# A change to a kernel

A Trainium2 kernel in raw Bass. Each change is traced through the code before it is run; then its result is given, and at the end why.

## The inputs

From the reference program:

~~~python
kernel_name = 'mk_seq_preln_d4_jaxref_r8_4e0b3b'
~~~

The reference program's inputs, by name, type and shape:

~~~text
L0_attn_x: float32 [16, 512, 128]
L0_attn_qkv_w: float32 [128, 384]
L0_attn_qkv_b: float32 [384]
L0_attn_out_w: float32 [128, 128]
L0_attn_out_b: float32 [128]
L0_attn_norm1_w: float32 [128]
L0_attn_norm2_w: float32 [128]
L0_attn_mlp_w1: float32 [128, 512]
L0_attn_mlp_b1: float32 [512]
L0_attn_mlp_w2: float32 [512, 128]
L0_attn_mlp_b2: float32 [128]
L0_ffn_W_r: float32 [128, 128]
L0_ffn_W_k: float32 [128, 128]
L0_ffn_W_v: float32 [128, 128]
L0_ffn_mu_r: float32 [128]
L0_ffn_mu_k: float32 [128]
L1_attn_Wq: float32 [128, 16, 64]
L1_attn_Wkv_down: float32 [128, 32]
L1_attn_Wk_up: float32 [32, 16, 64]
L1_attn_Wv_up: float32 [32, 16, 64]
L1_attn_Wout: float32 [16, 64, 128]
L1_ffn_router_w0: float32 [128, 32]
L1_ffn_wg0: float32 [32, 128, 64]
L1_ffn_wu0: float32 [32, 128, 64]
L1_ffn_wd0: float32 [32, 64, 128]
L1_ffn_router_w1: float32 [128, 32]
L1_ffn_wg1: float32 [32, 128, 64]
L1_ffn_wu1: float32 [32, 128, 64]
L1_ffn_wd1: float32 [32, 64, 128]
L2_attn_Wq: float32 [128, 128]
L2_attn_bq: float32 [128]
L2_attn_Wk: float32 [128, 128]
L2_attn_bk: float32 [128]
L2_attn_Wv: float32 [128, 128]
L2_attn_bv: float32 [128]
L2_attn_Wo: float32 [128, 128]
L2_attn_bo: float32 [128]
L2_ffn_router_w: float32 [8, 128]
L2_ffn_expert_weights: float32 [8, 128, 128]
L3_attn_norm_w: float32 [128]
L3_attn_in_proj_w: float32 [772, 128]
L3_attn_conv_w: float32 [512, 4]
L3_attn_conv_b: float32 [512]
L3_attn_dt_bias: float32 [4]
L3_attn_A_log: float32 [4]
L3_attn_D_param: float32 [4]
L3_attn_gate_w: float32 [256]
L3_attn_out_proj_w: float32 [128, 256]
L3_ffn_gamma1: float32 [128]
L3_ffn_Wq: float32 [128, 128]
L3_ffn_bq: float32 [128]
L3_ffn_Wdown: float32 [128, 64]
L3_ffn_bdown: float32 [64]
L3_ffn_Wup: float32 [64, 256]
L3_ffn_bup: float32 [256]
L3_ffn_Wo: float32 [128, 128]
L3_ffn_bo: float32 [128]
L3_ffn_gamma2: float32 [128]
L3_ffn_Wg: float32 [128, 8]
L3_ffn_bg: float32 [8]
L3_ffn_We: float32 [8, 128, 128]
~~~

## The kernel

This version passes the check below. Parts that the changes do not touch are left out, as marked.

~~~python
from contextlib import ExitStack
import numpy as np
import concourse.bass as bass
from concourse import mybir
ALU = mybir.AluOpType
ACT = mybir.ActivationFunctionType
AX = mybir.AxisListType.X
F32 = mybir.dt.float32
BF16 = mybir.dt.bfloat16
U32 = mybir.dt.uint32
I32 = mybir.dt.int32
SEQS, T, D = 16, 512, 128
TAPS = 4
PAD = TAPS - 1
# ... lines 15 to 38 left out
def program(nc, dram, x_in, out, sorted_x, sorted_y, kept_x, routes, returns, starts):
    with ExitStack() as ctx:
# ... lines 41 to 56 left out
        F = pair_sb("f", [P, PAD + T])
# ... lines 58 to 74 left out
        def cut(q, at, *shape):
            n = int(np.prod(shape))
            assert at + n <= 7168
            v = arena[q][:, at:at + n]
            names = " ".join("abc"[:len(shape)])
            kw = {k: s for k, s in zip("abc", shape)}
            return v.rearrange(f"p ({names}) -> p {names}", **kw) if len(shape) > 1 else v
        twin = [ctx.enter_context(nc.psum_tensor(f"twin{i}", [P, 2, 512], F32)) for i in range(4)]
        bank = [twin[i // 2][:, i % 2] for i in range(8)]
        def pb(q, b):
            return bank[4 * q + b]
        def pb3(q, b, n=4):
            return bank[4 * q + b].rearrange("p (t d) -> p t d", t=n)
# ... lines 88 to 95 left out
                if len(self) == len(pool_of_signals):
                    pool_of_signals.append(ctx.enter_context(nc.semaphore(f"signal{len(self)}")))
                self[name] = pool_of_signals[len(self)]
                return self[name]
        setup = {name: ctx.enter_context(nc.semaphore(name)) for name in ("weights_loaded", "absorbed", "exp_a", "zeros",
                                                                          "fronts_clear")}
        loaded_first = [name for name in dram if name not in EXPERTS_ONLY]
        with nc.Block() as block:
            @block.sync
            def _(sp):
                for name in loaded_first:
                    sp.dma_start(W[name], dram[name]).then_inc(setup["weights_loaded"], 16)
                sp.wait_ge(setup["weights_loaded"], 16 * len(loaded_first))
            @block.gpsimd
            def _(pool):
                pool.memset(minus_half[:], -0.5)
                pool.memset(zeros[:], 0.0).then_inc(setup["zeros"], 1)
                for q in PAIR:
                    pool.memset(normed[q], 0.0)
                for q in PAIR:
                    pool.memset(VA[q][:], 1.0)
                    pool.memset(F[q][:], 0.0)
            @block.tensor
            def _(pe):
                pe.wait_ge(setup["weights_loaded"], 16 * len(loaded_first))
                for h in range(H):
                    o, c = HD1 * (h % 2), h // 2
                    last = pe.matmul(bank[h % 2][:, (h // 2) * LAT:(h // 2 + 1) * LAT], W["l1_wq_t"][o:o + HD1, c],
                                     W["l1_wk_t"][o:o + HD1, c], start=True, stop=True)
                for h in range(H):
                    o, c, g, j = HD1 * (h % 2), h // 2, h // HG, h % HG
                    last = pe.matmul(bank[2 + h % 2][LAT * j:LAT * (j + 1), g * P:(g + 1) * P],
                                     W["l1_wv_t"][o:o + HD1, c], W["l1_wout"][o:o + HD1, c],
                                     start=True, stop=True)
                last.then_inc(setup["absorbed"], 1)
            @block.vector
            def _(dve):
                dve.wait_ge(setup["absorbed"], 1)
                aq = absorbed_q[:].rearrange("p g (k two c) -> p two (g k) c", k=2, two=2)
                for par in range(2):
                    dve.tensor_copy(aq[:, par], bank[par][:, 0:8 * LAT].rearrange("p (h c) -> p h c", c=LAT))
                for j in range(HG):
                    of_head = slice(LAT * j, LAT * (j + 1))
                    dve.tensor_copy(absorbed_o[of_head], bank[2 + j % 2][of_head].rearrange("p (g d) -> p g d", g=HG))
                dve.tensor_scalar(one_minus_mu[:], W["l0f_mu"], -1.0, 1.0, ALU.mult, ALU.add)
                dve.tensor_tensor(taps_in[:], W["l3_cw"], W["l3_win"][:, DI:DI + 4 * P].unsqueeze(1).broadcast_to(
                    [P, TAPS, 4 * P]), ALU.mult)
                dve.wait_ge(setup["exp_a"], 1)
                dve.tensor_scalar(neg_a[:], neg_a[:], -1.0, None, ALU.mult)
            @block.scalar
            def _(act):
                act.wait_ge(setup["weights_loaded"], 16 * len(loaded_first))
                act.activation(neg_a[:], W["l3_alog"], ACT.Exp).then_inc(setup["exp_a"], 1)
                act.wait_ge(setup["zeros"], 1)
                for rows in sorted_x:
                    fronts = rows[0:NE1 * REGION].rearrange("(e r) d -> e r d", r=REGION)[:, 0:BLOCK]
                    act.dma_start(fronts.rearrange("e (p i) d -> p e (i d)", i=2),
                                  zeros[:].unsqueeze(1).broadcast_to([P, NE1, 2 * D])
                                  ).then_inc(setup["fronts_clear"], 16)
        l0_k4 = [cut(q, 0, HG, T) for q in PAIR]
        l0_q4 = [cut(q, 2048, HG, T) for q in PAIR]
        l0_kcs = [cut(q, 4096, NT, 2, P) for q in PAIR]
        l0_qcs = [cut(q, 5120, 2, T) for q in PAIR]
        l0_st = [cut(q, 6144, (NT - 1) * 2 * (H * (DH + 1) + 24)).rearrange("p (c s d) -> p c s d", c=NT - 1, s=2)
                 for q in PAIR]
        l0_spare = [got[q][:].rearrange("p n d -> p (n d)") for q in PAIR]
        l0_q = [l0_spare[q][:, 1536:2048] for q in PAIR]
        l0_pt = [ring[:, 2 * n:2 * n + 2] for n in range(3)] + [
            l0_spare[q][:, 512:1536].rearrange("p (e t) -> p e t", e=2) for q in PAIR]
        l0_inv = [HR[n][:].rearrange("p t d -> p (t d)") for n in range(2)]
        l0_tmp = [HR[q][:].rearrange("p t d -> p (t d)")[:, 0:2 * H * (DH + 1)].rearrange("p (s c) -> p s c", s=2)
                  for q in PAIR]
        l0_y = [[B[q][:].rearrange("p t d -> p (t d)"), cut(q, 4096, T), cut(q, 4608, T), l0_q[q]] for q in PAIR]
        VAT = [VA[q][:, 0:NT * H * (DH + 1)].rearrange("p (t h c) -> p t h c", t=NT, h=H) for q in PAIR]
        l0_gelu = [cut(q, 0, 4, T) for q in PAIR]
        at_q = [cut(q, 0, HG, T) for q in PAIR]
        at_lat = [cut(q, 2048, T) for q in PAIR]
        at_lv = [cut(q, 2560, NT, LAT) for q in PAIR]
        at_rows = [cut(1, 5760 + 256 * n, 256).bitcast(BF16) for n in range(2)]
        at_split = [cut(n, 6272, 256).bitcast(BF16).rearrange("p (i j r) -> p i j r", i=NT, j=HG) for n in range(2)]
# ... lines 176 to 182 stand in the diff
        at_kq = [(B[q][:].rearrange("p t d -> p (t d)"), HR[q][:].rearrange("p t d -> p (t d)")) for q in PAIR]
        at_pt["l2"] = ([cut(q, 4768, 2, T) for q in PAIR] + [ring[:, 2 * n:2 * n + 2] for n in range(3)])
        at_shift = [cut(q, 5792, NT, HG, LAT) for q in PAIR]
        at_y = [[t[q][:].rearrange("p t d -> p (t d)") for t in (A, B, HR)] + [cut(q, 6656, T)] for q in PAIR]
        mo_lg = [cut(q, 0, 8, NE1) for q in PAIR]
        mo_ex = [cut(q, 256, 8, NE1) for q in PAIR]
        mo_m8 = [cut(q, 512, 8, 8) for q in PAIR]
        mo_i8 = [cut(q, 576, 8, 8) for q in PAIR]
        mo_if = [cut(q, 640, 8, 8) for q in PAIR]
        mo_w = [cut(q, 704, 4, 8) for q in PAIR]
        mo_c = [cut(q, 736, 8, NE1) for q in PAIR]
        mo_t = [cut(q, 992, 8, NE1) for q in PAIR]
        mo_c3 = [cut(q, 1248, 8 * 48) for q in PAIR]
        mo_ct = [cut(q, 1632, 512) for q in PAIR]
        mo_ones = [cut(q, 1248, 128).bitcast(BF16).rearrange("p (t c) -> p t c", t=NT) for q in PAIR]
        mo_rank = [cut(q, 1632, NT, GROUPS * NE1) for q in PAIR]
        mo_fb = [cut(q, 2656, 2, T) for q in PAIR]
        ma_xc = [cut(q, 0, 4, T) for q in PAIR]
        ma_xt = [cut(q, 2048, NT, DI) for q in PAIR]
        ma_bt = [cut(q, 3072, NT, P) for q in PAIR]
        ma_xd = [cut(q, 3584, NT, DI) for q in PAIR]
        ma_z = [cut(q, 4608, NT, DI) for q in PAIR]
        ma_y = [cut(q, 5632, NT, DI) for q in PAIR]
        ma_sm = [cut(q, 6656, 16, 16) for q in PAIR]
        ma_tmp = [cut(q, 6912, DI) for q in PAIR]
        ht_q = [cut(q, 0, NT, D) for q in PAIR]
        ht_pr = [cut(q, 512, 2048) for q in PAIR]
        ht_pool = [[cut(q, 4736, 2048), ring[:].rearrange("p a t -> p (a t)")[:, 0:2048]] for q in PAIR]
        ht_kv = [cut(q, 4224, 2, 2 * D) for q in PAIR]
        ht_sc = [cut(q, 2560, NT, H, H) for q in PAIR]
        ht_o = [cut(q, 3584, NT, D) for q in PAIR]
        ht_sm = [cut(q, 4096, 2, NT * H) for q in PAIR]
        ht_dt = [cut(q, 4224, T) for q in PAIR]
        ex_in = [t[q][:].rearrange("p t d -> p (t d)") for t in (A, B, HR) for q in PAIR]
        ex_wd = [cut(g, 0, NE1 * P) for g in range(GROUPS)]
        ex_out = [cut(0, 4096 + T * i, T) for i in range(3)]
        ex_w = [cut(1, 4096 + T * i, 2, 2 * P) for i in range(3)]
        ex_turned = [cut(1, 5632 + T * i, T) for i in range(2)]
        ex_silu = [cut(1, 6656 + 2 * P * i, 2 * P) for i in range(2)]
        flat = ring[:].rearrange("p a t -> p (a t)")
        ex_h = [flat[:, 2 * P * i:2 * P * (i + 1)] for i in range(2)]
        ex_routes = flat[:, 512:1280].rearrange("p (s c) -> p s c", s=SEQS)
        ex_back = flat[:, 1280:1792].rearrange("p (s c) -> p s c", s=SEQS)
        ex_one = flat[:, 1792:2304].rearrange("p (n e) -> p n e", e=NE1)
        ex_tab = [flat[:, 2304 + 64 * i:2368 + 64 * i].rearrange("p (g e) -> p g e", g=GROUPS) for i in range(8)]
        ex_start = flat[:, 2816:2820].rearrange("p (v g) -> p v g", v=2)
        ex_start_i = flat[:, 2820:2824].bitcast(I32)
        ex_delta = flat[:, 2832:2896].rearrange("p (g e) -> p g e", g=GROUPS)
        ex_found = flat[:, 2896:2912]
        ident, ident_b = W["ident"], W["ident_b"]
        LN = ("ln", 1e-5)
        norms_of_layer = [[LN, ("rms", 1e-6, D), ("rms", 1e-6, D)], [LN], [LN], [LN], [LN], [LN],
                          [LN, ("rms", 1e-5, D), ("rms", 1e-5, DI)], [LN, ("rms", 1e-6, D), ("rms", 1e-6, D)]]
        def clear_signals():
            numbers = sorted(s.num for s in pool_of_signals)
            assert numbers == list(range(numbers[0], numbers[-1] + 1)), numbers
            nc.vector.sem_clear(range(numbers[0], numbers[-1] + 1))
            nc.all_engine_barrier()
        def forget(pool, *signals):
            for signal in signals:
                pool.dma_reset(range(signal.num, signal.num + 1))
        def send_rows(pool, sg):
            for q in PAIR:
                for n in range(SLOTS_OF_SEQ):
                    r = n % (NT * GROUPS)
                    pool.indirect_dma_start(sorted_x[r % GROUPS],
                                            bass.IndirectOffsetOnAxis(ap=slot_of[:, q, n:n + 1], axis=0),
                                            normed[q][:, r // GROUPS], None).then_inc(sg["m_sent"], 16)
        def fetch_rows(pool, sg, numbers):
            for m in numbers:
                q, n = divmod(m, SLOTS_OF_SEQ)
                pool.indirect_dma_start(got[q][:, n], None, sorted_y,
                                        bass.IndirectOffsetOnAxis(ap=back[:, q, n:n + 1].bitcast(U32), axis=0)
                                        ).then_inc(sg["m_got"], 16)
        for first, last in PARTS:
            if first == L1_EXPERTS + 1:
                sg = Signals()
                with nc.Block(no_gpsimd_drain=True) as block:
                    @block.sync
                    def _(sp):
# ... lines 263 to 322 left out
                    def _(pe):
                        def turn_rows(u):
# ... lines 325 to 327 left out
                            for n in range(NT):
                                i = pe.transpose(bank[u % 2][:, P * n:P * (n + 1)], ex_in[u % AHEAD][:, P * n:P * (n + 1)],
                                                 ident)
                            i.then_inc(sg["e_turn"], 1)
                        def gate_and_up(u):
# ... lines 333 to 336 left out
                            for part in range(2):
                                for b in range(2):
                                    i = pe.matmul(bank[2 + u % 2][HID * b:HID * (b + 1), BLOCK * part:BLOCK * (part + 1)],
# ... lines 340 to 362 left out
                    def _(act):
                        for u in range(UNITS + 1):
                            if u < UNITS:
# ... lines 366 to 368 left out
                                act.activation(ex_turned[u % 2], bank[u % 2], ACT.Copy).then_inc(sg["e_turned"], 1)
                            if u >= 1:
# ... lines 371 to 374 left out
                                act.activation(ex_silu[v % 2], bank[2 + v % 2][:, 0:BLOCK], ACT.Silu
                                               ).then_inc(sg["e_silu"], 1)
                    @block.vector
                    def _(dve):
# ... lines 379 to 431 left out
                        for u in range(UNITS + 1):
                            if u < UNITS:
# ... lines 434 to 437 left out
                                dve.tensor_tensor(ex_h[u % 2], ex_silu[u % 2], bank[2 + u % 2][:, BLOCK:2 * BLOCK],
# ... lines 439 to 450 left out
            with nc.Fori(0, SEQS // 2) as pair:
                sg = Signals()
                with nc.Block(no_gpsimd_drain=True) as block:
# ... lines 454 to 493 left out
                    def _(pool):
# ... lines 495 to 508 left out
                        def l1_masks():
# ... lines 510 to 528 left out
                            for c in range(-2, QUARTETS + 1):
                                split(c + 1)
                                for u in range(STEPS_OF):
                                    mask("l1", c, u)
                        def l2_masks():
# ... lines 534 to 537 left out
                            for c in range(QUARTETS):
                                for u in range(STEPS_OF):
                                    mask("l2", c, u)
# ... lines 541 to 593 left out
                    def _(dve):
# ... lines 595 to 628 left out
                        def twin_attention(tag, beside):
                            def maxima(c, u):
# ... lines 631 to 634 left out
                                for e in range(2):
                                    j = 2 * (u % 2) + e
                                    at = 0
                                    for i in TILES_OF[u // 2]:
                                        w = P * (i + 1)
                                        into = at_nmax[c % 4][:, i, j:j + 1] if tag == "l1" else at_shift[c % 2][
# ... lines 641 to 646 left out
                            def divide(c):
# ... lines 648 to 651 left out
                                if tag == "l1":
                                    dve.wait_ge(sg["l1_values"], 3 * (c + 1))
                                    dve.tensor_tensor(at_y[q][g], bank[6], at_inv[tag], ALU.mult).then_inc(sg["l1_y"], 1)
                                else:
                                    dve.tensor_tensor(at_y[q][g], at_y[q][g], at_inv[tag], ALU.mult).then_inc(sg["l2_y"], 1)
                            def shift(c):
# ... lines 658 to 661 left out
                                dve.tensor_tensor(at_q4[q][:, g], at_q4[q][:, g], bank[7],
                                                  ALU.add).then_inc(sg["l2_shifted"], 1)
                            for c in range(-2, QUARTETS + 1):
                                for u in range(STEPS_OF):
                                    maxima(c + 2, u)
                                    beside(c, u)
                                    if tag == "l2" and u == 1:
                                        shift(c + 1)
                                    if u == (2 if tag == "l1" else 3):
                                        divide(c - 1)
                        def l0_attention():
# ... lines 673 to 710 left out
                            def take_states(q):
                                for c in range(NT - 1):
                                    dve.wait_ge(sg["l0_state_mm"], (NT - 1) * q + c + 1)
                                    s_ps = bank[STATE_BANK[q][c]][:, 0:2 * H * (DH + 1)].rearrange("p (s c) -> p s c", s=2)
# ... lines 715 to 755 left out
                        def l0_channel_mix():
                            for q in PAIR:
                                layernorm_apply(q, "c_a")
                            for q in PAIR:
                                dve.wait_ge(sg["c_f"], q + 1)
                                for s in range(2):
                                    done(dve.tensor_scalar(l0_qcs[q][:, s], F[q][:, PAD - 1:PAD - 1 + T], one_minus_mu[:, s:s + 1], None,
                                                           ALU.mult))
                                    dve.scalar_tensor_tensor(l0_qcs[q][:, s], F[q][:, PAD:], W["l0f_mu"][:, s:s + 1],
# ... lines 765 to 775 left out
                        def l1_attention():
                            for q in PAIR:
                                layernorm_apply(q, "l1_a")
                            def take_latents(q):
                                dve.wait_ge(sg["l1_lat_mm"], q + 1)
                                dve.tensor_copy(at_lat[q], bank[7 - q]).then_inc(sg["l1_lat"], 1)
                            def take_latent_values(q):
                                dve.wait_ge(sg["l1_lv_mm"], q + 1)
                                dve.tensor_copy(at_lv[q], bank[4 + 3 * q][:, 0:NT * LAT].rearrange(
# ... lines 785 to 792 left out
                            twin_attention("l1", beside)
# ... lines 794 to 885 left out
                        def l2_attention():
# ... lines 887 to 905 left out
                            twin_attention("l2", beside)
# ... lines 907 to 912 left out
                        def gated_input(q, e, k, tag, used):
# ... lines 914 to 916 left out
                            dve.tensor_tensor(mo_fb[q][:, e % 2], F[q][:, PAD:], pb(q, 1 + e % 2),
# ... lines 918 to 1159 left out
                    def _(act):
                        top = [0]
                        def to_f(q, wait, n, ready, scale=1.0, b=0):
                            act.wait_ge(sg[wait], n)
                            act.activation(F[q][:, PAD:], pb(q, b), ACT.Copy, scale=scale).then_inc(sg[ready], 1)
                        def twin_attention(tag, beside):
                            act.preload_act_table_set("natural_log_exp_and_others")
                            def exponents(c, u):
# ... lines 1168 to 1174 left out
                                act.activation(at_pt[tag][n % len(at_pt[tag])][:, :, 0:w],
                                               twin[SLOT["scores_t", c, u] % 3][:, :, 0:w],
                                               ACT.Exp, scale=1.0 if tag == "l1" else DH ** -0.5).then_inc(sg[tag + "_exp"], 1)
                            def take_values(c):
# ... lines 1179 to 1182 left out
                                act.activation(at_y[q][g], bank[6], ACT.Copy).then_inc(sg["l2_taken"], 1)
                            def invert(c):
# ... lines 1185 to 1189 left out
                                act.activation(at_inv[tag], bank[7], ACT.Ln).then_inc(sg[tag + "_log"], 1)
                                act.wait_ge(sg[tag + "_log"], c + 1)
                                act.activation(at_inv[tag], at_inv[tag], ACT.Exp, scale=-1.0).then_inc(sg[tag + "_inverse"], 1)
                            def take_max_rows(c):
# ... lines 1194 to 1196 left out
                                act.activation(at_rows[c % 2], bank[7].bitcast(BF16)[:, 0:T],
                                               ACT.Copy).then_inc(sg["l1_max_rows"], 1)
                            for c in range(-2, QUARTETS + 1):
                                for u in range(STEPS_OF):
                                    exponents(c, u)
                                    beside(c, u)
                                    if tag == "l1" and u == 1:
                                        invert(c - 1)
                                    if tag == "l1" and u == 2:
                                        take_max_rows(c + 1)
                                    if tag == "l2" and u == 1:
                                        take_values(c - 1)
                                    if tag == "l2" and u == 2:
# ... lines 1210 to 1215 left out
                        def l0_attention():
# ... lines 1217 to 1223 left out
                            def take_rows(n):
                                q, j, s = n // 8, n % 8 // 2, n % 2
                                act.wait_ge(sg["l0_rows_mm"], n + 1)
                                act.activation((l0_k4, l0_q4)[s][q][:, j], bank[ROWS_BANK[q][n % 2]], ACT.Relu,
                                               bias=W["l0_b4"][:, HG * s + j:HG * s + j + 1]).then_inc(sg["l0_rows"], 1)
                            def invert(c):
# ... lines 1230 to 1232 left out
                                act.activation(l0_inv[c % 2], bank[6 + c % 2], ACT.Ln, bias=W["l0_eps"][:, 0:1]
# ... lines 1234 to 1239 left out
                            for c in range(QUARTETS + 2):
# ... lines 1241 to 1243 left out
                                if 1 <= c < QUARTETS + 1:
                                    act.wait_ge(sg["l0_av"], c)
                                    act.activation(l0_y[(c - 1) // HG][(c - 1) % HG], bank[4 + (c - 1) % 2], ACT.Copy
# ... lines 1247 to 1265 left out
                        def l1_attention():
                            def take_turned(q):
                                act.wait_ge(sg["l1_turn"], q + 1)
                                act.activation(F[q][:, PAD:], bank[6 + q], ACT.Copy).then_inc(sg["l1_f"], 1)
                            def take_queries(n):
                                act.wait_ge(sg["l1_q_mm"], n + 1)
                                act.activation(at_q[n // HG][:, n % HG], bank[QUERY_BANK[n]], ACT.Copy,
# ... lines 1273 to 1281 left out
                            twin_attention("l1", beside)
# ... lines 1283 to 1287 left out
                        def l2_attention():
# ... lines 1289 to 1304 left out
                            twin_attention("l2", beside)
# ... lines 1306 to 1375 left out
                    def _(pe):
# ... lines 1377 to 1381 left out
                        def tokens_by(q, b, w, width):
                            for t in range(NT):
                                i = pe.matmul(pb(q, b)[:, t * width:(t + 1) * width],
                                              F[q][:, PAD + t * P:PAD + (t + 1) * P], w, start=True, stop=True)
                            return i
                        def twin_attention(tag, row_sets, of_value, beside):
# ... lines 1388 to 1398 left out
                            def scores(c, u):
                                if not 0 <= c < QUARTETS:
                                    return
                                if tag == "l2" and u == 0:
                                    pe.wait_ge(sg[f"l2_rows{c // HG}{c % HG}"], 16 * 2 * HG)
                                if tag == "l1" and u == 0:
                                    pe.wait_ge(sg["l1_q"], c + 1)
                                    pe.wait_ge(sg["l1_lat"], c // HG + 1)
                                if (tag, c, u) == ("l1", 0, 2):
                                    pe.wait_ge(sg["l1_lv"], 1)
                                if (tag, c, u) == ("l1", 0, 4):
                                    pe.wait_ge(sg["l1_q"], 4)
                                keys, queries = row_sets(c)
                                s = slot("scores", c, u)
                                at = 0
                                for i in TILES_OF[u // 2]:
                                    w = P * (i + 1)
                                    for e in range(2):
                                        r = rows_of(2 * (u % 2) + e)
                                        last = pe.matmul(s[:, e, at:at + w], queries[r, P * i:P * (i + 1)], keys[r, 0:w],
                                                         start=(at == 0), stop=True, skip_group_check=True)
                                    at += w
                                last.then_inc(sg[tag + "_scores"], 1)
                            def scores_t(c, u):
                                if not 0 <= c < QUARTETS:
                                    return
                                keys, queries = row_sets(c)
                                if tag == "l2" and u == 0:
                                    pe.wait_ge(sg["l2_shifted"], c + 1)
                                s = slot("scores_t", c, u)
                                at = 0
                                for m in KEYS_OF[u // 2]:
                                    w = T - P * m
                                    for e in range(2):
                                        r = rows_of(2 * (1 - u % 2) + e)
                                        last = pe.matmul(s[:, e, at:at + w], keys[r, P * m:P * (m + 1)], queries[r, P * m:T],
                                                         start=(at == 0), stop=(tag == "l2"), skip_group_check=True)
                                    at += w
                                if tag == "l1":
                                    if u == 0:
                                        pe.wait_ge(sg["l1_max_rows"], c + 1)
                                    at = 0
                                    for m in KEYS_OF[u // 2]:
                                        w = T - P * m
                                        for e in range(2):
                                            r = rows_of(2 * (1 - u % 2) + e)
                                            last = pe.matmul(s[:, e, at:at + w], W["ones_b"][r], at_rows[c % 2][r, P * m:T],
                                                             start=False, stop=True, skip_group_check=True)
                                        at += w
                                last.then_inc(sg[tag + "_scores_t"], 1)
                            def weigh(c, b, into, weights):
                                at = 0
                                for m in KEYS_OF[b]:
                                    w = T - P * m
                                    for j in range(HG):
                                        n = STEPS_OF * c + 2 * b + 1 - j // 2
                                        last = pe.matmul(bank[into][rows_of(j), P * m:T], weights(m, j),
                                                         at_pt[tag][n % len(at_pt[tag])][:, j % 2, at:at + w],
                                                         start=(m == 0), stop=(m == NT - 1), skip_group_check=True)
                                    at += w
                                return last
                            def sums(c, b):
                                if not 0 <= c < QUARTETS:
                                    return
                                pe.wait_ge(sg["l1_masked"], STEPS_OF * c + 2 * b + 2)
                                if b == 0:
                                    pe.wait_ge(sg["l1_max_rows"], min(c + 2, QUARTETS))
                                    if c >= 1:
                                        pe.wait_ge(sg["l1_log"], c)
                                last = weigh(c, b, 7, lambda m, j: W["ones"][:, 0:LAT])
                                if b == 2:
                                    last.then_inc(sg["l1_sums"], 1)
                            def values(c, b):
                                if not 0 <= c < QUARTETS:
                                    return
                                q, g = divmod(c, HG)
                                pe.wait_ge(sg[tag + "_masked"], STEPS_OF * c + 2 * b + 2)
                                if b == 0 and c >= 1:
                                    pe.wait_ge(sg["l1_y" if tag == "l1" else "l2_taken"], c)
                                if (tag, c, b) == ("l1", 0, 0):
                                    pe.wait_ge(sg["l1_q"], QUARTETS)
                                weigh(c, b, 6, lambda m, j: of_value(q, m, HG * g + j)).then_inc(sg[tag + "_values"], 1)
                            def turn_max(c):
                                if not 0 <= c < QUARTETS:
# ... lines 1483 to 1489 stand in the diff
                                        last = pe.transpose(bank[7].bitcast(BF16)[:, P * i:P * (i + 1)],
                                                            at_split[c % 2][:, i].rearrange("p j r -> p (j r)"), ident_b)
                                else:
                                    pe.wait_ge(sg["l2_max"], STEPS_OF * (c + 1))
                                    for i in range(NT):
                                        last = pe.transpose(bank[7][:, P * i:P * (i + 1)],
                                                            at_shift[c % 2][:, i].rearrange("p j r -> p (j r)"), ident)
                                last.then_inc(sg[tag + "_max_turned"], 1)
                            def spread_sums(c):
                                if not 0 <= c < QUARTETS:
                                    return
                                q, g = divmod(c, HG)
                                pe.wait_ge(sg["l2_taken"], c + 1)
                                pe.wait_ge(sg["l2_shifted"], min(c + 3, QUARTETS))
                                pe.matmul(bank[7], W["sel_sum"], at_y[q][g], start=True, stop=True
                                          ).then_inc(sg["l2_sums"], 1)
                            for c in range(-2, QUARTETS + 1):
                                for u in range(STEPS_OF):
                                    scores_t(c, u)
                                    scores(c + 2, u)
                                    beside(c, u)
                                    if tag == "l1":
                                        if u == 0:
                                            values(c - 1, 1)
                                        elif u == 1:
                                            sums(c - 1, 2)
                                        elif u == 2:
                                            turn_max(c + 1)
                                            values(c - 1, 2)
                                        elif u == 3:
                                            sums(c, 0)
                                        elif u == 4:
                                            values(c, 0)
                                        else:
                                            sums(c, 1)
                                    elif u == 0:
                                        values(c - 1, 1)
                                    elif u == 1:
                                        turn_max(c + 1)
                                        values(c - 1, 2)
                                    elif u == 2:
                                        spread_sums(c - 1)
                                    elif u == 4:
                                        values(c, 0)
                        def l0_attention():
                            for q in PAIR:
                                turn(q, B[q], "l0_b", q + 1, "l0_turn")
                            for q in PAIR:
                                pe.wait_ge(sg["l0_f"], q + 1)
                                pe.matmul(pb(q, 0), W["l0_wqkv"][:, 0:D], F[q][:, PAD:], start=True,
                                          stop=True).then_inc(sg["l0_q_mm"], 1)
                                for half in range(2):
                                    for u in range(2):
                                        t = 2 * half + u
                                        i = pe.matmul(pb(q, 2 + half)[:, u * 2 * D:(u + 1) * 2 * D],
                                                      F[q][:, PAD + t * P:PAD + (t + 1) * P], W["l0_wqkv"][:, D:3 * D],
                                                      start=True, stop=True)
                                    i.then_inc(sg["l0_kv_mm"], 1)
                            def rows_of(g):
                                return slice(LAT * g, LAT * (g + 1))
                            def project_rows(n):
                                q, j, s = n // 8, n % 8 // 2, n % 2
                                if n < 8:
                                    pe.wait_ge(sg["l0_f"], 2)
                                if n % 8 >= 2:
                                    pe.wait_ge(sg["l0_rows"], n - 1)
                                pe.matmul(bank[ROWS_BANK[q][n % 2]], W[("l0_wk4", "l0_wq4")[s]][:, j], F[q][:, PAD:],
                                          start=True, stop=True).then_inc(sg["l0_rows_mm"], 1)
                            def scores(n):
                                c4, half = divmod(n, 2)
                                q, j = divmod(c4, HG)
                                if half == 0:
                                    pe.wait_ge(sg["l0_rows"], 16 if q else 8)
                                if n == 1:
                                    pe.wait_ge(sg["l0_kcs"], 1)
                                if n >= 2:
                                    pe.wait_ge(sg["l0_probt"], n - 1)
                                for c in range(NT):
                                    tok = slice(P * c, P * (c + 1))
                                    for e in range(2):
                                        r = rows_of(2 * half + e)
                                        i = pe.matmul(twin[n % 2][:, e, tok], l0_k4[q][r, j, tok], l0_q4[q][r, j, tok],
                                                      start=(c == 0), stop=True, skip_group_check=True)
                                i.then_inc(sg["l0_scores"], 1)
                            def states(q):
                                pe.wait_ge(sg["l0_kcs"], q + 1)
                                pe.wait_ge(sg["l0_q"], 2)
                                for c in range(NT - 1):
                                    if c == 2:
                                        pe.wait_ge(sg["l0_state_taken"], q + 1)
                                    into = bank[STATE_BANK[q][c]]
                                    for s in range(2):
                                        i = pe.matmul(into[:, s * H * (DH + 1):(s + 1) * H * (DH + 1)],
                                                      l0_kcs[q][:, c, s], VA[q][:, H * (DH + 1) * c:H * (DH + 1) * (c + 1)],
                                                      start=True, stop=True)
                                    i.then_inc(sg["l0_state_mm"], 1)
                            def values(c4):
# ... lines 1587 to 1592 left out
                                into = bank[4 + c4 % 2]
# ... lines 1594 to 1606 left out
                            def spread_norms(c4):
# ... lines 1608 to 1613 left out
                                pe.matmul(bank[6 + c4 % 2], W["sel_sum"], l0_y[q][j], start=True, stop=True
# ... lines 1615 to 1644 left out
                            for q in PAIR:
                                pe.wait_ge(sg["l0_f3"], q + 1)
                                for m in range(4):
                                    if m >= 2:
                                        pe.wait_ge(sg["l0_gelu"], 4 * q + m - 1)
                                    pe.matmul(pb(q, 2 + m % 2), W["l0_w1"][:, m * P:(m + 1) * P], F[q][:, PAD:], start=True,
# ... lines 1651 to 1676 left out
                        def l1_attention():
                            def turn_input(q):
                                pe.wait_ge(sg["l1_a"], q + 1)
                                for t in range(NT):
                                    i = pe.transpose(bank[6 + q][:, t * P:(t + 1) * P], A[q][:, t], ident)
                                i.then_inc(sg["l1_turn"], 1)
                            def latents(q):
                                pe.wait_ge(sg["l1_f"], q + 1)
                                pe.matmul(bank[7 - q], W["l1_wd4"], F[q][:, PAD:], start=True,
                                          stop=True).then_inc(sg["l1_lat_mm"], 1)
                            def latent_values(q):
                                for t in range(NT):
                                    i = pe.matmul(bank[4 + 3 * q][:, t * LAT:(t + 1) * LAT],
                                                  F[q][:, PAD + t * P:PAD + (t + 1) * P], W["l1_wd4"][:, 0:LAT],
                                                  start=True, stop=True)
                                i.then_inc(sg["l1_lv_mm"], 1)
                            def queries(n):
                                pe.matmul(bank[QUERY_BANK[n]], absorbed_q[:, n % HG], F[n // HG][:, PAD:], start=True,
# ... lines 1695 to 1733 left out
                            twin_attention("l1", row_sets, of_value, beside)
# ... lines 1735 to 1756 left out
                        def l2_attention():
                            for q in PAIR:
                                turn(q, A[q], "l2_a", q + 1, "l2_turn", b=3)
                            for q in PAIR:
                                pe.wait_ge(sg["l2_f"], q + 1)
                                for s, w in enumerate(("l2_wk", "l2_wq")):
                                    pe.matmul(pb(q, s), W[w], F[q][:, PAD:], start=True,
# ... lines 1764 to 1772 left out
                            twin_attention("l2", row_sets, of_value, beside)
                            for q in PAIR:
                                pe.wait_ge(sg["l2_y"], 2 * HG)
# ... lines 1776 to 1812 left out
                        def l3_mamba():
# ... lines 1814 to 1818 left out
                            for q in PAIR:
                                for c in range(4):
                                    if c >= 2:
                                        pe.wait_ge(sg["l3_xc"], 4 * q + c - 1)
                                    for k in range(TAPS):
                                        i = pe.matmul(pb(q, c % 2), taps_in[:, k, c * P:(c + 1) * P], F[q][:, k:k + T],
                                                      start=(k == 0), stop=(k == TAPS - 1))
                                    i.then_inc(sg["l3_xb_mm"], 1)
                                for half in range(2):
                                    if half:
                                        pe.wait_ge(sg["l3_z"], 2 * q + 1)
                                    for u in range(2):
                                        t = 2 * half + u
                                        i = pe.matmul(pb(q, 2)[:, u * DI:(u + 1) * DI], F[q][:, PAD + t * P:PAD + (t + 1) * P],
# ... lines 1833 to 1904 left out
                        def l3_ffn():
                            for q in PAIR:
                                turn(q, B[q], "f_b", q + 1, "f_turn")
                            for q in PAIR:
                                pe.wait_ge(sg["f_f"], q + 1)
                                pe.matmul(pb(q, 0)[0:64], W["l3f_wd"], F[q][:, PAD:], start=True,
# ... lines 1911 to 2082 left out
~~~

## The check

Each version is built for the chip and then run in the instruction-level simulator with its race detector on. The run must end, and the outputs must be finite and agree with the reference within bounds. A version can fail by a data race, a semaphore race, a deadlock, NaN or inf, wrong values, a read of memory that it has not written, or a refusal by the build. The simulator fills memory that was never written with NaN and refuses most reads of bytes that still belong to an earlier tile.

## Change 1, to the kernel above

~~~diff
--- before.py
+++ after.py
@@ -176,7 +176,7 @@
         at_rest = [cut(1, 6528 + 16 * n, NT, HG) for n in range(2)]
         at_nmax = [cut(1, 6560 + 16 * n, NT, HG) for n in range(4)]
         at_pt = {"l1": [cut(n // 3, 2688 + 1024 * (n % 3), 2, T) for n in range(STEPS_OF)]}
-        at_inv = {"l1": cut(0, 5760, T), "l2": F[1][:, PAD:]}
+        at_inv = {"l1": cut(0, 5760, T), "l2": bank[7]}
         at_k4 = [cut(q, 0, HG, T) for q in PAIR]
         at_q4 = [cut(q, 2048, HG, T) for q in PAIR]
         at_va = [cut(q, 4096, NT, H * (DH + 1) + 24) for q in PAIR]
@@ -1483,7 +1483,7 @@
                                     return
                                 inverted = c - (1 if tag == "l1" else 2)
                                 if inverted >= 1:
-                                    pe.wait_ge(sg[tag + "_log"], inverted)
+                                    pe.wait_ge(sg["l1_log" if tag == "l1" else "l2_y"], inverted)
                                 if tag == "l1":
                                     pe.wait_ge(sg["l1_part"], 5 * (c + 1))
                                     for i in range(NT):
~~~

### Trace

1. Hunk one rebinds `at_inv["l2"]` from `F[1][:, PAD:]` in SBUF to `bank[7]`, which is `twin[3][:, 1]`, [P, 512] F32 PSUM. Users are the ACT `invert` and the DVE `divide`. Hunk two makes the l2 form of `turn_max` wait on `l2_y` instead of `l2_log`, with the same count `c - 2`; l1 keeps `l1_log`.

2. Operand legality. `act.activation(at_inv[tag], bank[7], ACT.Ln)` now reads and writes PSUM in place, then Exp does the same. The Trainium skill's PSUM page allows ScalarE 4-byte PSUM writes, and the view is F32. The divide is `tensor_tensor(at_y[q][g], at_y[q][g], at_inv[tag], ALU.mult)`: `at_y` is SBUF (A, B, HR or arena), so only one tensor input is PSUM. Shapes agree at 512 columns. Nothing is refused here.

3. Who uses bank 7 in the l2 form of `twin_attention`, per printed code: PE `turn_max(c)` writes it, DVE `shift(c)` reads it, PE `spread_sums(c)` writes it, ACT `invert(c)` reads it and now writes it, and DVE `divide(c)` now reads it. The lifetime of a sum therefore extends from the Ln to the divide. `HG` is 4 (from `n % 8 // 2`), and PE waits for `l2_y` at `2 * HG`, so `QUARTETS` is 8.

4. Can the new wait deadlock? At PE iteration c, u=1, `turn_max(c+1)` waits for `l2_y >= c-1`, thus divide(c-2), which DVE issues at iteration c-1, u=3. The same call waits for `l2_max >= STEPS_OF * (c+2)`, whose last maxima is DVE iteration c-1, u=5, later than that divide in DVE's strict FIFO. The new wait asks for nothing from DVE beyond what this `l2_max` wait already needs. Its sum came from `spread_sums(c-2)` at PE iteration c-1, u=2, already issued. No cycle appears.

5. First trips. At c=-1, `turn_max(0)` has inverted=-2 and waits for no divide; c=0 likewise. At c=1, `turn_max(2)` has inverted=0, and `spread_sums(0)` at u=2 is the first sum. At c=2, `turn_max(3)` waits for `l2_y >= 1`: divide(0) is done before bank 7 is overwritten.

6. Middle trip, c=4: `turn_max(5)` waits for `l2_y >= 3`, so divide(2) is done. Then `spread_sums(3)` waits for `l2_shifted >= min(6, 8)`, so shift(5) has read its row. Each sum is protected because a `turn_max` stands between two consecutive `spread_sums`.

7. Last trips. Does that protection last? At c=6, `turn_max(7)` waits for `l2_y >= 5` (divides 0..4), then `spread_sums(5)` fills bank 7 at u=2. At c=7, `turn_max(8)` returns at `if not 0 <= c < QUARTETS`, so it makes no wait. `spread_sums(6)` at u=2 waits only for `l2_taken >= 7` and `l2_shifted >= min(9, 8) = 8`, then writes bank 7. The reader to be protected is divide(5), at DVE iteration 6, u=3.

8. Do those two waits imply divide(5)? `l2_shifted` 8 comes from shift(7) at DVE iteration 6, u=1, which precedes divide(5). `l2_taken` 7 comes from ACT `take_values(6)` at iteration 7, u=1. The exact u=2 call site and opening lines of `invert` are left out; with invert(5) at iteration 6, ACT order covers its Ln and Exp but not the DVE divide that follows Exp. An `l2_y` wait in invert(5), if one exists, could cover only divide(4), since divide(5) consumes its output.

9. Other routes from DVE to PE: maxima end at DVE iteration 5 (`maxima(7, u)`), so later score slots carry no later DVE work. `scores_t(7, 0)` waits for `l2_shifted` 8, again before divide(5). The printed `values` waits concern masks and `l2_taken`. The l2 `beside` and the `slot` waits are left out; no printed line supplies the edge.

10. The same gap recurs at c=8: `spread_sums(7)` waits for `l2_taken` 8 and `l2_shifted` 8, neither of which covers divide(6) at DVE iteration 7, u=3. Formerly this was harmless: the divide read F[1], and only the Ln read bank 7, ordered through ACT to `l2_taken`.

11. Weighing: operands are legal and no hang shows. The fault is a PE write of bank 7 against DVE's read of the same bank and quadrants, unordered for the last two sums. The PSUM page makes this a collision as well. Wrong values could follow, but the race detector should meet the unordered pair first. The forecast is a data race in l2 on bank 7.

Verdict before the run: it fails with a data race (chance of passing: 8 in 100).

### Result

The version failed with a data race.

~~~text
PsumBankConflict: PSUM bank conflict (core 0): PE WRITE(twin3) and the earlier DVE READ(twin3) both use PSUM bank 7, partitions 0-31, and nothing orders them: the earlier instruction is DVE instruction #5076 and engine PE is only synchronized with DVE instructions through #5075.
Prior Instruction I-11794 : DVE TensorTensor wait:S[signal39]>=6 out=[dt.float32@b1_set:[[512, 128], [1, 512]]] in=[dt.float32@b1_set:[[512, 128], [1, 512]], dt.float32@twin3_set+512:[[1024, 128], [1, 512]]] op=AluOpType.mult  update:S[signal40]++1
Current Instruction I-13418 :  PE Matmult wait:S[signal38]>=8 out=[dt.float32@twin3_set+512:[[1024, 128], [1, 512]]] in=[dt.float32@hres1_set:[[512, 128], [1, 512]], dt.float32@w_sel_sum_set:[[128, 128], [1, 128]]] start_tensor_calc=True stop_tensor_calc=True tile_size=(128, 128) tile_position=(0, 0)  update:S[signal91]++1
~~~

## Trying a fix

Steps 7 and 8 found it: `hres1` marks PE `spread_sums(6)`, `b1` marks `divide(5)`, DVE #5076; PE knows only #5075. `spread_sums(c)` needs `l2_y >= c`; placed there, the wait also cures step 10's `spread_sums(7)`, which the skipped `turn_max` cannot.

~~~diff
--- before.py
+++ after.py
@@ -1502,4 +1502,6 @@
                                 pe.wait_ge(sg["l2_taken"], c + 1)
                                 pe.wait_ge(sg["l2_shifted"], min(c + 3, QUARTETS))
+                                if c >= 1:
+                                    pe.wait_ge(sg["l2_y"], c)
                                 pe.matmul(bank[7], W["sel_sum"], at_y[q][g], start=True, stop=True
                                           ).then_inc(sg["l2_sums"], 1)
~~~

Every sum written to bank 7 now follows the divide of the sum before it. Counts 6 and 7 cover the two open trips; earlier ones repeat what `turn_max` already waits for. No cycle shows: `divide(c - 1)` needs `spread_sums(c - 1)`, issued one PE iteration earlier. The remaining risk is a left-out `beside` or `slot` line that touches bank 7 or makes DVE wait for later PE work, which seems unlikely. Chance of passing: 90 in 100.

The patched version passed the check.

The run confirms that the added wait removes the reported conflict and that the check meets no other; the patched version was not run on a chip. It cures the fault: the read completes before the bank is overwritten. For sums 1 to 5 the wait repeats one already made by `turn_max`. The last two sums give up their freedom to be written before the preceding divide ends. Both hunks of the change stay.

## Why change 1 failed

The rule is the bank conflict, and the PSUM page of the Trainium skill supports it: a TensorE write that overlaps a VectorE read of one bank and quadrant raises `PSUM_COLLISION` and can corrupt the read. Before the change the divide read F[1], so the sum did not have to stay in bank 7 until then. A run on the chip can therefore give wrong results if the two overlap, and also if the write lands wholly before the read, since `divide(5)` then multiplies by the next sum in place of its own inverse (not run).

The trace in hindsight. The forecast was right, and steps 7 and 8 decided it.

Step 6 overreaches with "Each sum is protected": a working `turn_max` stands in five of the seven gaps between consecutive sums; steps 7 and 10 find the other two. Step 10's "only the Ln read bank 7" holds for the sums alone: `shift` also reads `bank[7]`, for the turned maxima, ordered by `l2_shifted`.

Steps 8 and 10 rest on the left-out call site of `invert`, and step 9 leaves the l2 `beside` and `slot` waits open. The message settles that nothing orders this pair. Step 10's second gap, `spread_sums(7)` against `divide(6)`, was not reported; in the patched version `l2_y` >= 7 closes it.

To carry over. When a value is moved into a PSUM bank that is reused, check each later write of that bank against the new last reader, especially in the final trips where a helper that carried the wait returns early.
